# A change to a kernel

A Trainium2 kernel in raw Bass. Each change is traced through the code before it is run; then its result is given, and at the end why.

## The inputs

From the reference program:

~~~python
kernel_name = 'mk_early_fusion_embed_d1_tok_img768_r4_a48635'
~~~

The reference program's inputs, by name, type and shape:

~~~text
x: float32 [64, 3, 64, 64]
x_txt: int32 [64, 32]
fside_BS_position: float32 [64, 32]
fside_BS_age: float32 [64, 32]
itok_BS_0_3: int32 [64, 32]
L0_tok_gamma: float32 [768]
L0_tok_beta: float32 [768]
L0_tok_W_proj: float32 [192, 768]
L0_tok_b_proj: float32 [192]
L0_txt_token_emb: float32 [8000, 192]
L0_txt_seg_emb: float32 [4, 192]
L0_txt_w_age: float32 [1, 191]
L0_txt_b_age: float32 [1, 191]
L0_txt_w0_age: float32 [1, 1]
L0_txt_b0_age: float32 [1, 1]
L0_txt_w_abs: float32 [1, 191]
L0_txt_b_abs: float32 [1, 191]
L0_txt_w0_abs: float32 [1, 1]
L0_txt_b0_abs: float32 [1, 1]
L0_txt_alpha_age: float32 []
L0_txt_alpha_abs: float32 []
L0_txt_alpha_seg: float32 []
L0_attn_bm_in_w: float32 [384, 192]
L0_attn_bm_in_b: float32 [384]
L0_attn_bm_out_w: float32 [192, 192]
L0_attn_bm_out_b: float32 [192]
L0_attn_m_in_w: float32 [768, 192]
L0_attn_m_conv_w: float32 [384, 4]
L0_attn_m_conv_b: float32 [384]
L0_attn_m_xproj_w: float32 [44, 384]
L0_attn_m_dt_w: float32 [384, 12]
L0_attn_m_dt_b: float32 [384]
L0_attn_m_A_log: float32 [384, 16]
L0_attn_m_D: float32 [384]
L0_attn_m_out_w: float32 [192, 384]
L0_attn_ln_g: float32 [192]
L0_attn_ln_b: float32 [192]
L0_ffn_router_w: float32 [8, 192]
L0_ffn_Wg: float32 [8, 768, 192]
L0_ffn_Wu: float32 [8, 768, 192]
L0_ffn_Wd: float32 [8, 192, 768]
~~~

## The kernel

This version passes the check below. Parts that the changes do not touch are left out, as marked.

~~~python
from contextlib import ExitStack
import math
import concourse.bass as bass
from concourse import mybir
F32 = mybir.dt.float32
BF16 = mybir.dt.bfloat16
I32 = mybir.dt.int32
ALU = mybir.AluOpType
ACT = mybir.ActivationFunctionType
AX = mybir.AxisListType
B, L, LI, LT = 64, 48, 16, 32
D, DI, NS, R = 192, 384, 16, 12
KH = D // 2
PD = 768
CB = 8
NCH = B // CB
T = CB * L
NT = T // 128
NC = DI // 128
NG = 4
GN = NS // NG
UD = NG * NC
U2 = 2 * UD
NRING = 4
HALF = GN // 2
AHEAD = 2
KC = 3
EPS = 1e-5
E, HF = 8, 768
# ... lines 30 to 36 stand in the diff
C3 = TWO_PI - C1 - C2
MAGIC = 12582912.0
PI_IN = 3.1415925
class Steps:
    def __init__(self, sem, names):
        self.sem, self.names = sem, names.split()
    def after(self, name, turn):
        return len(self.names) * turn + self.names.index(name) + 1
def wait(eng, sem, value):
    if isinstance(value, int) and value <= 0:
        return
    eng.wait_ge(sem, value)
def build_mamba(nc, a, dram, ident, logits, sem):
    with ExitStack() as ctx:
        def sb(name, shape, dt=F32):
            return ctx.enter_context(nc.sbuf_tensor(name, shape, dt))
        def pb(name, shape, dt=F32):
            return ctx.enter_context(nc.psum_tensor(name, shape, dt))
        ones = sb("ones", [128, 128])
        wxz = sb("wxz", [KH + 1, 2, 2, 2 * DI])
# ... lines 57 to 73 left out
        outb = dtw[0:1, 0:D]
        ln_g = sb("ln_g", [128, D])
        ln_b = sb("ln_b", [128, D])
        rw = sb("rw", [KH, 2, E])
# ... lines 78 to 93 left out
        hst = sb("hst", [128, NT, 6])
        hmv = sb("hmv", [128, NT, 2])
        hrs = sb("hrs", [128, 2, NT])
        h_new = sb("h_new", [128, NT, D])
        x1_new = sb("x1_new", [128, NT, D])
        xT = sb("xT", [KH + 1, 2, CB, L])
# ... lines 100 to 111 left out
        hb = sb("hb", [128, NT, D])
        hb_next = sb("hb_next", [128, NT, D])
        x1 = sb("x1", [128, NT, D])
        h2 = sb("h2", [128, NT, D])
        x3 = sb("x3", [128, NT, D])
        qst = sb("qst", [128, NT, 6])
        qmv = sb("qmv", [128, NT, 2])
        qrs = sb("qrs", [128, 2, NT])
        x3T = turns[0:KH].rearrange("p s t k -> p (s t k)").rearrange("p (k t) -> p k t", k=2)
        spare = yg[:].rearrange("p d o t -> p (d o t)")[:, 0:XW]
        bm_in = ring[0:KH, 0, :, :].rearrange("p n t -> p (n t)")[:, 0:2 * 2 * (D + 1)].rearrange("p (d j k) -> p d j k", d=2, j=2)
        inT = ring[0:KH, 1, :, :].rearrange("p n t -> p (n t)")[:, 0:2 * 2 * DI].rearrange("p (j o) -> p j o", j=2)
        outw = ring[0:KH, 2, :, :].rearrange("p n t -> p (n t)")[:, 0:2 * DI].rearrange("p (j o) -> p j o", j=2)
        bmoT = ring[0:KH, 3, :, :].rearrange("p n t -> p (n t)")[:, 0:2 * D].rearrange("p (j o) -> p j o", j=2)
# ... lines 126 to 130 left out
        py = pb("py", [128, 512])
        states = [pb(f"states{i}", [128, 1024]) for i in range(2)]
        pf = [pb(f"pf{i}", [128, 512]) for i in range(2)]
        pq = pb("pq", [128, 512])
        fold_in = sem("folded_weights_loaded")
        w_in = sem("weights_loaded")
# ... lines 137 to 157 left out
        free = [sem(f"front{i}_freed") for i in range(2)]
# ... lines 159 to 165 left out
        x3_out = sem("x3_stored")
# ... lines 167 to 170 left out
        ds = Steps(sem("dir_act"), "silu x0 exp0 x1 exp1 ln")
        qv = Steps(sem("back_dve"), "stat aggr stat3 aggr3")
        qp = Steps(sem("back_pool"), "norm gain h2 x3")
        qa = Steps(sem("back_act"), "ln rs ln3 rs3")
        FJOBS = [("xT0", 1), ("xT1", 1)]
        for d in range(2):
            x, z = ([(f"xz{d}_{NC * i + o}", 1) for o in range(NC)] for i in range(2))
            rest = [(f"bc{d}", 1)] + [(f"dt{d}_{o}", 1) for o in range(NC)]
            FJOBS += x + rest + z if d == 0 else x + z[:2] + rest + z[2:]
# ... lines 180 to 200 left out
        def alone(eng):
            eng.sem_inc(passes[eng.engine.name], 1)
        def sp_load(sp, c):
            if not isinstance(c, int) or c > 0:
                wait(sp, fp.sem, fp.after("theta", c - 1))
                alone(sp)
                wait(sp, fv.sem, fv.after("pstat", c - 1))
                alone(sp)
                wait(sp, img_ps, c)
                alone(sp)
                wait(sp, rows_in, 64 * c)
                alone(sp)
            sp.dma_start(ids[:], a["ids"][bass.ds(c, 1)].rearrange("a p k -> p (a k)")).then_inc(ids_in, 16)
            sp.dma_start(taus[:], a["taus"][bass.ds(c, 1)].rearrange("a p k -> p (a k)")).then_inc(ids_in, 16)
            sp.dma_start(ptok[:], a["p_tok"][bass.ds(c, 1)].rearrange("a p k -> p (a k)")).then_inc(patch_in, 16)
            sp.dma_start(pT[:].rearrange("p k t -> p (k t)"), a["p_T"][bass.ds(c, 1)].rearrange("a p k -> p (a k)")).then_inc(patch_in, 16)
        def pool_rows(gp, c):
            gp.wait_ge(ids_in, 32 * c + 32)
            wait(gp, fv.sem, fv.after("txt3", c - 1))
            alone(gp)
            for t in range(2):
                gp.indirect_dma_start(tok_rows[:, t, :], None, a["tok_emb"], bass.IndirectOffsetOnAxis(ap=ids[:, t:t + 1], axis=0)).then_inc(rows_in, 16)
                gp.indirect_dma_start(seg_rows[:, t, :], None, a["seg_emb"], bass.IndirectOffsetOnAxis(ap=ids[:, 2 + t:3 + t], axis=0)).then_inc(rows_in, 16)
        def pool_keep(gp, c):
            gp.wait_ge(fv.sem, fv.after("x1", c))
            wait(gp, hb_ok, c)
            gp.tensor_tensor(hb_next[:], h_new[:], ln_b[:].unsqueeze(1).to_broadcast([128, NT, D]), ALU.add).then_inc(hb_next_ok, 1)
        def pool_kept(gp, c):
            gp.wait_ge(hb_next_ok, c + 1)
            wait(gp, qp.sem, qp.after("h2", c - 1))
            alone(gp)
            gp.tensor_copy(hb[:], hb_next[:]).then_inc(hb_ok, 1)
        def act_keep(act, c):
            act.wait_ge(fv.sem, fv.after("x1", c))
            wait(act, qfree, QJ * (c - 1) + 2)
            act.activation(x1[:], x1_new[:], ACT.Copy).then_inc(x1_ok, 1)
        def pe_img(pe, c):
            pe.wait_ge(patch_in, 32 * c + 32)
            wait(pe, qfree, QJ * (c - 2) + 2)
            for k in range(PD // 128):
                mm = pe.matmul(pq[:, 0:D], pT[:, k, :], gw[:, k, :], start=(k == 0), stop=(k == PD // 128 - 1))
            mm.then_inc(img_ps, 1)
        def dve_patch_stats(v, c):
# ... lines 244 to 250 left out
            alone(v)
# ... lines 252 to 254 left out
        def pool_phase(gp, c):
            gp.wait_ge(ids_in, 32 * c + 32)
            wait(gp, fa.sem, fa.after("lin", c - 1))
            alone(gp)
            wait(gp, fv.sem, fv.after("res3", c - 1))
            alone(gp)
# ... lines 261 to 265 left out
            for s in range(2):
                o = gp.tensor_tensor(theta[:, s], theta[:, s], b_tau[:, s, :].unsqueeze(1).to_broadcast([128, 2, D]), ALU.add)
            o.then_inc(fp.sem, 1)
        def whole_turns(eng, c):
            eng.wait_ge(fp.sem, fp.after("theta", c))
            wait(eng, qfull, QJ * (c - 2))
            alone(eng)
# ... lines 273 to 276 left out
            alone(eng)
# ... lines 278 to 293 left out
        def act_sin(act, c):
# ... lines 295 to 305 left out
            act.activation(resid[:, :, :, D - 1:D], theta[:, :, :, D - 1:D], ACT.Copy).then_inc(fa.sem, 1)
        def dve_embed(v, c):
# ... lines 308 to 330 left out
            for t in range(NT):
# ... lines 332 to 336 left out
            alone(v)
            for t in range(NT):
# ... lines 339 to 345 left out
        def dve_x1(v, c):
# ... lines 347 to 349 left out
            if not isinstance(c, int) or c > 0:
                wait(v, full[JOB["xT1"][0]], nfull[JOB["xT1"][0]] * (c - 1) + JOB["xT1"][1] + 1)
            for t in range(NT):
                o = v.tensor_scalar(x1_new[:, t, :], h_new[:, t, :], hmv[:, t, 0:1], hrs[:, 1, t:t + 1], ALU.subtract, ALU.mult)
            o.then_inc(fv.sem, 1)
        def pe_xT(pe, c):
            pe.wait_ge(fv.sem, fv.after("x1", c))
            for k in range(2):
                p = job_start(pe, f"xT{k}", c)
                for t in range(NT):
                    mm = pe.transpose(p[0:KH, 128 * t:128 * t + 128], x1_new[:, t, k * KH:(k + 1) * KH], ident[:])
                mm.then_inc(jsem(f"xT{k}", "full"), 1)
        def act_xT(act, c):
            if not isinstance(c, int) or c > 0:
                wait(act, full[JOB[f"xz1_{2 * NC - 1}"][0]], nfull[JOB[f"xz1_{2 * NC - 1}"][0]] * (c - 1) + JOB[f"xz1_{2 * NC - 1}"][1] + 1)
                wait(act, full[JOB[f"xz1_{2 * NC - 2}"][0]], nfull[JOB[f"xz1_{2 * NC - 2}"][0]] * (c - 1) + JOB[f"xz1_{2 * NC - 2}"][1] + 1)
            for k in range(2):
                p = job_wait(act, f"xT{k}", c)
                act.activation(xT[0:KH, k, :, 0:LI], p[0:KH, 0:128].rearrange("p (b l) -> p b l", b=CB), ACT.Copy)
                o = act.activation(xT[0:KH, k, :, LI:L], p[0:KH, 128:T].rearrange("p (b l) -> p b l", b=CB), ACT.Copy)
                o.then_inc(jsem(f"xT{k}", "free"), 1)
        def pe_xz(pe, c, d, tiles):
            if tiles[0] == 0:
                job_read(pe, "xT1", c)
            for o in tiles:
                p = job_start(pe, f"xz{d}_{o}", c)
                for k in range(2):
                    rows = KH + k
                    mm = pe.matmul(p[:, 0:T], wxz[0:rows, d, k, 128 * o:128 * o + 128], xT[0:rows, k].rearrange("p b l -> p (b l)"), start=(k == 0), stop=(k == 1))
                mm.then_inc(jsem(f"xz{d}_{o}", "full"), 1)
        def act_xz(act, c, d, tiles):
# ... lines 381 to 385 left out
            for o in tiles:
                p = job_wait(act, f"xz{d}_{o}", c)
                if o < NC:
                    out = xc[:, o, :, KC:KC + L]
                    act.activation(out, p[:, 0:T].rearrange("p (b l) -> p b l", b=CB), ACT.Copy)
                    op = act.activation(ea[:, o, :], p[:, 0:T], ACT.Identity, scale=cw[:, o, KC:KC + 1], bias=cb[:, o:o + 1])
                else:
                    op = act.activation(zs[:, d, o - NC, :], p[:, 0:T], ACT.Copy)
                op.then_inc(jsem(f"xz{d}_{o}", "free"), 1)
# ... lines 395 to 408 left out
        def act_silu(act, c, d):
            e = 2 * c + d
            act.preload_act_table_set("silu_and_others")
            if not isinstance(e, int) or e > 0:
# ... lines 413 to 415 left out
                op = act.activation(zs[:, 1 - d], zs[:, 1 - d], ACT.Silu)
            if not isinstance(c, int) or c < NCH:
                act.wait_ge(dv.sem, dv.after("conv2b", e))
                wait(act, y_ok, UD * (e - 1))
                op = act.activation(u[:, d], ea[:], ACT.Silu)
            op.then_inc(ds.sem, 1)
            act.preload_act_table_set("natural_log_exp_and_others")
        def pe_bc(pe, c, d):
            e = 2 * c + d
            pe.wait_ge(ds.sem, ds.after("silu", e))
            p = job_start(pe, f"bc{d}", c)
            for i in range(NC):
                mm = pe.matmul(p[0:2 * NS + R, 0:T], xpw[:, i, :], u[:, d, i, :], start=(i == 0), stop=(i == NC - 1))
            mm.then_inc(jsem(f"bc{d}", "full"), 1)
        def act_bc(act, c, d):
# ... lines 431 to 433 left out
            act.activation(proj[:], p[0:2 * NS + R, 0:T], ACT.Copy).then_inc(jsem(f"bc{d}", "free"), 1)
        def sp_bc(sp, c, d):
            e = 2 * c + d
            job_read(sp, f"bc{d}", c)
            alone(sp)
            for ng in range(NG):
                wait(sp, brep_in[ng], 16 * (e - 1))
                alone(sp)
                wait(sp, crep_in[ng], 16 * (e - 1))
                alone(sp)
            sp.dma_start(dram["bc"][d], proj[0:2 * NS, :]).then_inc(bc_out, 16)
# ... lines 445 to 449 left out
        def act_dt(act, c, d, tiles):
            e = 2 * c + d
            if tiles[0] == 0:
                wait(act, dbu_ok, UD * (e - 1))
                act.wait_ge(ds.sem, ds.after("silu", e))
            for o in tiles:
                p = job_wait(act, f"dt{d}_{o}", c)
                act.activation(dtu[:, d, o, :], p[:, 0:T], ACT.Identity, bias=dtb[:, o:o + 1]).then_inc(jsem(f"dt{d}_{o}", "free"), 1)
            for o in tiles:
                job_read(act, f"dt{d}_{o}", c)
            part = slice(tiles[0], tiles[-1] + 1)
            step = min(tiles[0], 1)
            act.activation(ea[:, part], dtu[:, d, part], ACT.Abs).then_inc(ds.sem, 1)
            act.wait_ge(ds.sem, ds.after(f"x{step}", e))
            act.activation(ea[:, part], ea[:, part], ACT.Exp, scale=-1.0).then_inc(ds.sem, 1)
        def act_log(act, c, d):
            e = 2 * c + d
            act.wait_ge(ds.sem, ds.after("exp1", e))
            act.activation(dt_[:, d], ea[:], ACT.Ln, bias=1.0).then_inc(ds.sem, 1)
        def dve_steps(v, c, d):
            e = 2 * c + d
            v.wait_ge(ds.sem, ds.after("ln", e))
# ... lines 472 to 478 left out
        def sp_spread(sp, c, d, ng, which):
            e = 2 * c + d
            wait(sp, bc_out, 16 * (e + 1))
            alone(sp)
# ... lines 483 to 487 left out
            alone(sp)
            dst, landed, at = (brep, brep_in, 0) if which == "B" else (crep, crep_in, NS)
            src = dram["bc"][d, at + GN * ng:at + GN * ng + GN, :].rearrange("n t -> (n t)").partition_broadcast(128)
# ... lines 491 to 497 left out
        def act_decay(act, c, w):
            d, o, ng = unit(w)
            act.wait_ge(dv.sem, dv.after("dt", 2 * c + d))
            lo = 1 if d == 0 else 0
            src = dt_[:, d, o, :].rearrange("p (b l) -> p b l", b=CB)[:, :, lo:lo + L - 1]
            for i in range(2):
# ... lines 504 to 507 left out
                act.activation(start, zero_cols[:].unsqueeze(2), ACT.Copy)
                for k in range(HALF):
                    n = ng * GN + HALF * i + k
                    op = act.activation(x0[:, k, :, lo:lo + L - 1], src, ACT.Exp, scale=aneg[:, o, n:n + 1])
                op.then_inc(da_ok, 1)
        def pool_input(gp, c, w):
# ... lines 514 to 522 left out
            gp.tensor_tensor(ring[:, w % NRING], dtu[:, d, o, :].unsqueeze(1).to_broadcast([128, GN, T]), brep[:, ng], ALU.mult).then_inc(dbu_ok, 1)
# ... lines 524 to 535 left out
        def pe_sum(pe, c, w):
# ... lines 537 to 540 left out
            for i in range(GN):
                if i % HALF == 0:
                    pe.wait_ge(hc_ok, 2 * U + i // HALF + 1)
                mm = pe.matmul(py[:, 0:T], ident[:], ring[:, w % NRING, i, :], start=(ng == 0 and i == 0), stop=False)
            if ng == NG - 1:
                mm = pe.matmul(py[:, 0:T], skip_diag[:, o, :], u[:, d, o, :], start=False, stop=True)
            mm.then_inc(y_ok, 1)
        def dve_gate(v, c, d, o):
            e = 2 * c + d
            v.wait_ge(ds.sem, ds.after("silu", e + 1))
# ... lines 551 to 553 left out
            for lo, hi in ((0, LI), (LI, L)):
                yv, zv = (x.rearrange("p (b l) -> p b l", b=CB)[:, :, lo:hi] for x in (py[:, 0:T], zs[:, d, o, :]))
                ov = yg[:, d, o, CB * lo:CB * hi].rearrange("p (b l) -> p b l", b=CB)
                op = v.tensor_tensor(ov, yv, zv, ALU.mult)
            op.then_inc(gated, 1)
        def pe_out(pe, c, tiles):
            pe.wait_ge(gated, NC * (2 * c + 2))
            wait(pe, qfree, QJ * c + tiles[0] // 2)
            for t in tiles:
# ... lines 563 to 565 left out
                mm = pe.matmul(pq[:, at:at + D], ones[0:1, :], outb[:], start=False, stop=True)
            mm.then_inc(qfull, 1)
# ... lines 568 to 574 left out
        def dve_stat(v, c):
            v.wait_ge(qfree, QJ * c + 2)
            for t in range(NT):
# ... lines 578 to 580 left out
            alone(v)
            for t in range(NT):
# ... lines 583 to 589 left out
        def norm_h2(eng, c):
            eng.wait_ge(qa.sem, qa.after("rs", c))
            alone(eng)
            for t in range(NT):
# ... lines 594 to 596 left out
            eng.tensor_tensor(h2[:], h2[:], ln_g[:].unsqueeze(1).to_broadcast([128, NT, D]), ALU.mult).then_inc(qp.sem, 1)
# ... lines 598 to 600 left out
        def dve_stat3(v, c):
            v.wait_ge(qp.sem, qp.after("h2", c))
            for t in range(NT):
                o = v.bn_stats(qst[:, t, :], h2[:, t, :])
            o.then_inc(qv.sem, 1)
            v.wait_ge(qv.sem, qv.after("stat3", c))
            alone(v)
            for t in range(NT):
                o = v.bn_aggr(qmv[:, t, :], qst[:, t, :])
            o.then_inc(qv.sem, 1)
        def act_rs3(act, c):
            act.wait_ge(qv.sem, qv.after("aggr3", c))
            act.activation(qrs[:, 0, :], qmv[:, :, 1], ACT.Ln, bias=eps[:]).then_inc(qa.sem, 1)
            act.wait_ge(qa.sem, qa.after("ln3", c))
# ... lines 615 to 621 stand in the diff
                o = eng.tensor_scalar(x3[:, t, :], h2[:, t, :], qmv[:, t, 0:1], qrs[:, 1, t:t + 1], ALU.subtract, ALU.mult)
            o.then_inc(qp.sem, 1)
        def sp_store(sp, c, what):
            if what == "h2":
                sp.wait_ge(qp.sem, qp.after("h2", c))
            else:
                sp.wait_ge(qp.sem, qp.after("x3", c))
# ... lines 629 to 634 stand in the diff
            pe.wait_ge(qp.sem, qp.after("x3", c))
            wait(pe, qfree, QJ * c + 2 + k)
            if k == 0:
                pe.wait_ge(img_sb, min(c + 3, NCH) if isinstance(c, int) else c + 3)
            for t in range(NT):
                mm = pe.transpose(pq[0:KH, 128 * t:128 * t + 128], x3[:, t, k * KH:(k + 1) * KH], ident[:])
            mm.then_inc(qfull, 1)
        def act_x3T(act, c, k):
            act.wait_ge(qfull, QJ * c + 3 + k)
            if k == 0:
                act.wait_ge(fv.sem, fv.after("clamp", min(c + 2, NCH - 1) if isinstance(c, int) else c + 2))
            act.activation(x3T[:, k, :], pq[0:KH, 0:T], ACT.Copy).then_inc(qfree, 1)
        def pe_router(pe, c):
            wait(pe, qfree, QJ * c + 4)
            for t in range(NT):
                for k in range(2):
                    mm = pe.matmul(pq[:, E * t:E * t + E], x3T[:, k, 128 * t:128 * t + 128], rw[:, k, :], start=(k == 0), stop=(k == 1))
            mm.then_inc(qfull, 1)
        def dve_router(v, c):
            v.wait_ge(qfull, QJ * c + QJ)
            v.tensor_copy(logits[:, bass.ds(NT * c, NT), :].rearrange("p t e -> p (t e)"), pq[:, 0:NT * E]).then_inc(qfree, 1)
        block = ctx.enter_context(nc.Block())
        loads = [
# ... lines 658 to 666 left out
            (outb[:], a["outb"]), (ln_g[:], a["ln_g"].partition_broadcast(128)), (ln_b[:], a["ln_b"].partition_broadcast(128)),
            (rw[:].rearrange("p k e -> p (k e)"), a["rw"]),
# ... lines 669 to 672 left out
        def sp_setup(sp):
            for i, (dst, src) in enumerate(loads):
                if len(dst.shape) == 2 and len(src.shape) == 3:
                    src = src.rearrange("p a k -> p (a k)")
                sp.dma_start(dst, src).then_inc(w_in if i >= FOLDED else fold_in, 16)
                if i == FOLDED - 1:
                    sp_load(sp, 0)
        def pool_setup(gp):
            gp.memset(ones[:], 1.0)
            gp.memset(ident[:], 0.0).then_inc(set_pool, 1)
            gp.memset(spare, 0.0).then_inc(set_pool, 1)
            gp.wait_ge(set_pool, 2)
            gp.affine_select(out=ident[:], in_=ident[:], compare_op=ALU.not_equal, fill=1.0, base=0, pattern=[[-1, 128]], channel_multiplier=1).then_inc(set_pool, 1)
        def dve_setup(v):
            v.memset(xc[:].rearrange("p o b l -> p (o b l)"), 0.0)
            v.memset(zero_cols[:], 0.0)
            v.memset(xT[KH:KH + 1].rearrange("p k b l -> p (k b l)"), 1.0)
# ... lines 690 to 697 left out
            v.wait_ge(w_in, LOADED)
            v.tensor_scalar(am[:], alpha[:, 0:2], mask[:], None, ALU.mult)
            v.wait_ge(set_pool, 3)
            for o in range(NC):
                v.tensor_scalar(skip_diag[:, o, :], ident[:], dskip[:, o:o + 1], None, ALU.mult)
# ... lines 703 to 708 left out
        def pe_setup(pe):
            pe.wait_ge(fold_in, 16 * FOLDED)
            i = 0
            for d in range(2):
                for k in range(2):
                    for h in range(2):
                        for j in range(2):
                            mm = pe.matmul(banks[i][0:KH + k, 0:DI], bm_in[:, d, j, KH * k:KH * (k + 1) + k], inT[:, j, DI * h:DI * h + DI], start=(j == 0), stop=(j == 1))
                        mm.then_inc(set_pe, 1)
                        i += 1
            pe.wait_ge(w_in, LOADED)
# ... lines 720 to 727 left out
            for i in range(NC):
                for j in range(2):
                    mm = pe.matmul(banks[i][:, 0:D], outw[:, j, 128 * i:128 * i + 128], bmoT[:, j, :], start=(j == 0), stop=(j == 1))
            mm.then_inc(set_pe, 1)
        def act_setup(act):
            act.preload_act_table_set("natural_log_exp_and_others")
            i = 0
            for d in range(2):
                for k in range(2):
                    for h in range(2):
                        act.wait_ge(set_pe, i + 1)
                        act.activation(wxz[0:KH + k, d, k, DI * h:DI * h + DI], banks[i][0:KH + k, 0:DI], ACT.Copy).then_inc(set_act, 1)
                        i += 1
            act.wait_ge(w_in, LOADED)
            act.activation(aneg[:], aneg[:], ACT.Exp).then_inc(set_act, 1)
            act.wait_ge(set_pe, 9)
            act.activation(proj_sum[:], pf[1][:, 0:D], ACT.Copy)
            act.activation(proj_bias[:], pf[0][:, 0:D], ACT.Copy).then_inc(set_act, 1)
        def act_w2t(act):
            act.wait_ge(set_pe, 10)
            for i in range(NC):
                op = act.activation(w2t[:, i, :], banks[i][:, 0:D], ACT.Copy)
            op.then_inc(set_act, 1)
        def set_up(eng):
# ... lines 752 to 754 left out
            eng.wait_ge(w_in, LOADED)
        FRONT = {0: ["load", "rows"], 1: ["phase"], 3: ["reduce"], 5: ["sin"], 6: ["img"],
# ... lines 757 to 763 left out
        BACK = {2: ["out01"], 3: ["out01_add", "out2"], 4: ["out2_add"], 5: ["rs"], 6: ["h2"],
                8: ["stat3", "rs3"], 9: ["x3"], 15: ["x3T0"], 17: ["x3T0_out", "x3T1"], 19: ["x3T1_out"],
# ... lines 766 to 824 left out
        def early():
            for step in in_order(EARLY, 0, 0):
                if step[0] not in ("load", "rows"):
# ... lines 828 to 842 left out
        def epilogue():
            c = NCH - 1
# ... lines 845 to 847 left out
        def at_start(c):
            return isinstance(c, int) and c == 0
        def at_end(c):
            return isinstance(c, int) and c == NCH - 1
        def run(eng, steps, plan_steps):
            for what, c, k in plan_steps:
                if what in steps:
                    steps[what](eng, c, k)
        def program(eng, steps):
# ... lines 857 to 863 left out
            with eng.Fori(2, NCH - 1) as c:
                run(eng, steps, plan(c, False, False))
            run(eng, steps, plan(NCH - 1, False, True))
            run(eng, steps, epilogue())
        @block.sync
        def _(sp):
            sp_setup(sp)
            sp.wait_ge(set_pool, 3)
            sp.dma_start(dram["x3"][NTOK:NTOK + 128, :], spare).then_inc(filled, 16)
            sp.dma_start(dram["out"][NTOK:NTOK + 128, :], spare[:, 0:D]).then_inc(filled, 16)
            program(sp, {
                "load": lambda e, c, k: sp_load(e, c),
                "h2": lambda e, c, k: sp_store(e, c, "h2"),
                "x3": lambda e, c, k: sp_store(e, c, "x3"),
                "bc_store": lambda e, c, d: sp_bc(e, c, d),
# ... lines 879 to 885 stand in the diff
            pool_setup(gp)
            pool_rows(gp, 0)
            gp.wait_ge(w_in, LOADED)
            program(gp, {
                "rows": lambda e, c, k: pool_rows(e, c),
                "phase": lambda e, c, k: (pool_phase(e, c), None if at_start(c) else whole_turns(e, c)),
                "keep": lambda e, c, k: pool_keep(e, c),
                "kept": lambda e, c, k: pool_kept(e, c),
                "ahead": pool_input,
                "h2": lambda e, c, k: None if at_end(c) else norm_h2(e, c),
                "x3": lambda e, c, k: None if at_end(c) else norm_x3(e, c),
# ... lines 897 to 921 left out
        def _(v):
            dve_setup(v)
            program(v, {
# ... lines 925 to 936 left out
                "x3": lambda e, c, k: norm_x3(e, c) if at_end(c) else None,
# ... lines 938 to 953 left out
                "out01": lambda e, c, k: pe_out(e, c, (0, 1)),
                "out2": lambda e, c, k: pe_out(e, c, (2,)),
                "x3T0": lambda e, c, k: pe_x3T(e, c, 0),
                "x3T1": lambda e, c, k: pe_x3T(e, c, 1),
                "router": lambda e, c, k: pe_router(e, c),
            })
def build_experts(nc, a, dram, ident, logits, sem):
    with ExitStack() as ctx:
        def sb(name, shape, dt=F32):
# ... lines 963 to 969 stand in the diff
        dest_lo = sb("dest_lo", [128, NTT], I32)
        hi = sb("hi", [128, NTT], BF16)
        lo = sb("lo", [128, NTT], BF16)
        col_i = sb("col_i", [128, 128], I32)
        col = sb("col", [128, 128], BF16)
        spare_i = sb("spare_i", [128, 1], I32)
        spare_f = sb("spare_f", [128, 1])
        tri = sb("tri", [128, 128])
        every = sb("every", [128, 128])
        rev_i = sb("rev_i", [128, E], I32)
        rev = sb("rev", [128, E])
        tile_i = sb("tile_i", [128, NJ], I32)
        tile_f = sb("tile_f", [128, NJ])
        tile_b = sb("tile_b", [128, NJ], BF16)
# ... lines 984 to 1006 left out
        is_tile = sb("is_tile", [128, 2, NTT, NJ], BF16)
        id_tile = sb("id_tile", [128, 2, NTT, 2, NJ], BF16)
        is_row = sb("is_row", [128, 2, NTT, 128], BF16)
        empty = sb("empty", [128, NJ])
        token = sb("token", [128, NJ])
        place = sb("place", [128, NJ + 1], I32)
        begun = sb("begun", [128, NJ, E])
        le = sb("le", [128, NJ, E])
        of_tile = sb("of_tile", [128, NJ, E])
        owner_f = sb("owner_f", [1, NJ])
        owner = sb("owner", [1, NJ], I32)
# ... lines 1018 to 1024 stand in the diff
        ys = sb("ys", [128, 2, D])
# ... lines 1026 to 1036 stand in the diff
        rt_a = sem("routing_exp")
        rt_p = sem("routing_counts")
# ... lines 1039 to 1044 stand in the diff
        sg_ok = sem("gate_activated")
        hid_ok = sem("hidden_ready")
        ht_ps = sem("hidden_transposed")
        ht_sb = sem("hidden_turned_ready")
        y_ps = sem("down_done")
        y_sb = sem("rows_ready")
        ix_ok = sem("row_places_ready")
        own_ok = sem("own_weights_picked")
        wt_ok = sem("row_weights_ready")
        y_out = [sem(f"rows_scattered{b}") for b in range(2)]
        passes = {e: sem(f"expert_passes_{e}") for e in ("SP", "Pool")}
        def alone(eng):
            eng.sem_inc(passes[eng.engine.name], 1)
        block = ctx.enter_context(nc.Block())
        KT = HF // 128
        j_all = range(NJ)
        def bc_t(x):
            return x.unsqueeze(2).to_broadcast([128, NTT, E])
        def pool_gather(gp, j, b, r):
            gp.wait_ge(ix_ok, j + 1)
            if not isinstance(j, int):
                alone(gp)
            wait(gp, xt_ps, j - 1)
            if not isinstance(j, int):
                alone(gp)
            wait(gp, wt_ok, j - 1)
            if not isinstance(j, int):
                alone(gp)
            gp.indirect_dma_start(xs[:, b, :], None, dram["x3"], bass.IndirectOffsetOnAxis(ap=yidx[:, r:r + 1], axis=0)).then_inc(xs_in[b], 16)
# ... lines 1074 to 1101 stand in the diff
            for k in range(KT):
                mm = pe.transpose(hps[:, 128 * k:128 * k + 128], hid[:, 128 * k:128 * k + 128], ident[:])
            mm.then_inc(ht_ps, 1)
        def act_hT(act, j, b):
            act.wait_ge(ht_ps, j + 1)
            wait(act, y_ps, j - 1)
            act.activation(hidT[:, b, :], hps[:, 0:HF], ACT.Copy).then_inc(ht_sb, 1)
        def pe_down(pe, j, b, e):
            pe.wait_ge(ht_sb, j + 1)
            wait(pe, y_sb, j)
            for k in range(KT):
                mm = pe.matmul(yps[:, 0:D], hidT[:, b, 128 * k:128 * k + 128], wd[:, bass.ds(e, 1), k, :].rearrange("p a n -> p (a n)"), start=(k == 0), stop=(k == KT - 1))
            mm.then_inc(y_ps, 1)
        def dve_y(v, j, b, n):
            v.wait_ge(y_ps, j + 1)
            wait(v, y_out[b], 16 * n)
            v.wait_ge(wt_ok, j + 1)
            v.tensor_scalar(ys[:, b, :], yps[:, 0:D], yweight[:, b:b + 1], None, ALU.mult).then_inc(y_sb, 1)
        def dve_idx(v, j, b, n, r):
            wait(v, y_out[b], 16 * (n - 1))
# ... lines 1122 to 1128 stand in the diff
            gp.wait_ge(y_sb, j + 1)
            alone(gp)
            wait(gp, y_out[1 - b], 16 * (n + b))
            if not isinstance(n, int):
                alone(gp)
            gp.indirect_dma_start(dram["out"], bass.IndirectOffsetOnAxis(ap=yidx[:, r:r + 1], axis=0), ys[:, b, :], None, compute_op=ALU.add).then_inc(y_out[b], 16)
        def owner_of(pe, j):
            return pe.value_load(owner[0:1, bass.ds(j, 1)], min_val=0, max_val=E - 1)
        rv = Steps(sem("routing_dve"), "max0 eq0 cand0 best0 pick0 left max1 eq1 cand1 best1 pick1 both diff "
                   "totals cum tiles0 tiles1 tiles2 ends starts excl off map s slots slot in_tile at_row in_tile_b at_row_b "
                   "tile0 high0 low0 row0 tile1 high1 low1 row1 den w0 w1 of0 of1 row_w ge sum owner began of_tile empty token token2 place")
        def turn(v, op, name):
            op.then_inc(rv.sem, 1)
            v.wait_ge(rv.sem, rv.after(name, 0))
        def dve_route(v):
            def by_expert(x):
                return x[:].unsqueeze(1).to_broadcast([128, NTT, E])
# ... lines 1146 to 1170 left out
            v.tensor_scalar(hi[:], dest_hi[:], 1.0, None, ALU.add)
            v.tensor_copy(lo[:], dest_lo[:])
            v.tensor_scalar(place[:, NJ:NJ + 1], spare_f[:], -64.0, None, ALU.add).then_inc(mk_v, 1)
            v.wait_ge(mk_v, 3)
            v.wait_ge(rt_p, 1)
            turn(v, v.tensor_copy(totals[:], cnt[:, NTT * E:2 * NTT * E].rearrange("p (t e) -> p e t", e=E)), "totals")
            turn(v, v.tensor_tensor_scan(cum[:].rearrange("p e t -> p (e t)"), carry_on[:].rearrange("p e t -> p (e t)"), totals[:].rearrange("p e t -> p (e t)"), 0.0, ALU.mult, ALU.add), "cum")
            turn(v, v.tensor_scalar(tiles_i[:].unsqueeze(2), cum[:, :, NTT - 1:NTT], 127.0, 128.0, ALU.add, ALU.max), "tiles0")
# ... lines 1179 to 1183 left out
            turn(v, v.scalar_tensor_tensor(cum[:], starts[:].unsqueeze(2).to_broadcast([128, E, NTT]), 128.0, cum[:], ALU.mult, ALU.add), "off")
            turn(v, v.tensor_tensor(slotmap[:], cnt[:, 0:NTT * E].rearrange("p (t e) -> p t e", e=E), cum[:].rearrange("p e t -> p t e"), ALU.add), "map")
            turn(v, v.tensor_tensor(cand2[:], pick[:], slotmap[:].unsqueeze(1).to_broadcast([128, 2, NTT, E]), ALU.mult), "s")
# ... lines 1187 to 1192 left out
            for k in range(2):
                turn(v, v.tensor_tensor(is_tile[:, k], tile_b[:].unsqueeze(1).to_broadcast([128, NTT, NJ]), in_tile_b[:, k].unsqueeze(2).to_broadcast([128, NTT, NJ]), ALU.is_equal), f"tile{k}")
                turn(v, v.tensor_tensor(id_tile[:, k, :, 0, :], is_tile[:, k], hi[:].unsqueeze(2).to_broadcast([128, NTT, NJ]), ALU.mult), f"high{k}")
                turn(v, v.tensor_tensor(id_tile[:, k, :, 1, :], is_tile[:, k], lo[:].unsqueeze(2).to_broadcast([128, NTT, NJ]), ALU.mult), f"low{k}")
                turn(v, v.tensor_tensor(is_row[:, k], col[:].unsqueeze(1).to_broadcast([128, NTT, 128]), at_row_b[:, k].unsqueeze(2).to_broadcast([128, NTT, 128]), ALU.is_equal), f"row{k}")
# ... lines 1198 to 1204 left out
            turn(v, v.tensor_tensor(le[:], tile_f[:].unsqueeze(2).to_broadcast([128, NJ, E]), ends[:].unsqueeze(1).to_broadcast([128, NJ, E]), ALU.is_ge), "ge")
            turn(v, v.tensor_reduce(owner_f[:], le[0:1], AX.X, ALU.add), "sum")
            turn(v, v.tensor_scalar(owner[:], owner_f[:], float(E - 1), None, ALU.min), "owner")
            turn(v, v.tensor_tensor(begun[:], tile_f[:].unsqueeze(2).to_broadcast([128, NJ, E]), starts[:].unsqueeze(1).to_broadcast([128, NJ, E]), ALU.is_ge), "began")
            turn(v, v.tensor_tensor(of_tile[:], begun[:], le[:], ALU.subtract), "of_tile")
            v.wait_ge(rt_t, 1)
            turn(v, v.tensor_scalar(empty[:], cnt[:, 0:NJ], 0.0, spare_f[:], ALU.is_equal, ALU.mult), "empty")
            turn(v, v.tensor_scalar(token[:], cnt[:, 0:NJ], 64.0, -64.0, ALU.mult, ALU.add), "token")
            turn(v, v.tensor_tensor(token[:], cnt[:, NJ:2 * NJ], token[:], ALU.add), "token2")
            turn(v, v.tensor_tensor(place[:, 0:NJ], token[:], empty[:], ALU.add), "place")
        LAST = NJ - 1
        HEAD = 6
        def all_tiles(eng, step, last):
            for j in range(HEAD):
                step(j, j % 2, j // 2, j % 4)
            with eng.Fori(0, (NJ - HEAD - 1) // 4) as i:
                for r in range(4):
                    step(4 * i + HEAD + r, r % 2, 2 * i + (HEAD + r) // 2, (HEAD + r) % 4)
            last(LAST, LAST % 2, LAST // 2, LAST % 4)
# ... lines 1224 to 1242 stand in the diff
        @block.gpsimd
        def _(gp):
            gp.iota(rev_i[:], pattern=[[-1, E]], base=E, channel_multiplier=0)
            gp.iota(tile_i[:], pattern=[[1, NJ]], base=0, channel_multiplier=0)
            gp.iota(col_i[:], pattern=[[1, 128]], base=0, channel_multiplier=0)
            gp.iota(spare_i[:], pattern=[[0, 1]], base=NTOK + 64, channel_multiplier=1)
            gp.iota(dest[:], pattern=[[128 * NT, NCH], [1, NT]], base=0, channel_multiplier=NT)
            gp.memset(every[:], 1.0).then_inc(mk, 1)
            gp.wait_ge(mk, 1)
            gp.affine_select(out=tri[:], in_=every[:], compare_op=ALU.is_gt, fill=0.0, base=0, pattern=[[1, 128]], channel_multiplier=-1).then_inc(mk, 1)
            gp.wait_ge(weights_out, 16 * NCH)
            pool_gather(gp, 0, 0, 0)
            pool_gather(gp, 1, 1, 1)
            def tile(j, b, n, r):
                pool_gather(gp, j + 2, b, (r + 2) % 4)
                if not isinstance(j, int) or j > 0:
# ... lines 1259 to 1264 left out
        def _(act):
            act.wait_ge(rv.sem, rv.after("diff", 0))
# ... lines 1267 to 1277 left out
        def _(v):
# ... lines 1279 to 1281 left out
            def turned(j, b, n):
                dve_weight(v, j, b, n)
                dve_hid(v, j)
                if not isinstance(j, int) or j > 0:
# ... lines 1286 to 1294 left out
        def _(pe):
            pe.wait_ge(mk, 2)
            pe.wait_ge(rv.sem, rv.after("both", 0))
            pe.matmul(cnt[:, 0:NTT * E], tri[:], both[:].rearrange("p t e -> p (t e)"), start=True, stop=True)
            pe.matmul(cnt[:, NTT * E:2 * NTT * E], every[:], both[:].rearrange("p t e -> p (t e)"), start=True, stop=True).then_inc(rt_p, 1)
            for k in range(2):
                pe.wait_ge(rv.sem, rv.after(f"row{k}", 0))
                for t in range(NTT):
                    mm = pe.matmul(cnt[:, 0:2 * NJ], is_row[:, k, t, :], id_tile[:, k, t].rearrange("p a j -> p (a j)"), start=(k == 0 and t == 0), stop=(k == 1 and t == NTT - 1))
            mm.then_inc(rt_t, 1)
            pe.wait_ge(rv.sem, rv.after("owner", 0))
            pe_xT(pe, 0, 0, 1)
# ... lines 1307 to 1313 stand in the diff
                    pe_down(pe, j - 1, 1 - b, owner_of(pe, j - 1))
                if read_next:
                    ahead["expert"] = owner_of(pe, j + 1)
                pe_hT(pe, j)
            for j in range(HEAD):
                pe.wait_ge(w_in[j], 32)
                tile(j, j % 2, j // 2, j % 4)
            for e in range(HEAD, E):
                pe.wait_ge(w_in[e], 32)
            with pe.Fori(0, (NJ - HEAD - 1) // 4) as i:
                for r in range(4):
                    tile(4 * i + HEAD + r, r % 2, 2 * i + (HEAD + r) // 2, 0, read_next=r < 3)
            tile(LAST, 0, LAST // 2, 0, follows=False)
# ... lines 1327 to 1333 stand in the diff
        "bc": nc.dram_tensor("b_c_rows", [2, 2 * NS, T], F32, kind="Internal").ap(),
        "out": out,
    }
    with ExitStack() as ctx:
        def sem(name):
            return ctx.enter_context(nc.semaphore(name))
        ident = ctx.enter_context(nc.sbuf_tensor("ident", [128, 128], F32))
        logits = ctx.enter_context(nc.sbuf_tensor("logits", [128, NTT, E], F32))
        build_mamba(nc, a, dram, ident, logits, sem)
        build_experts(nc, a, dram, ident, logits, sem)
def lay_out(f):
    import numpy as np
    def rows(x, p):
        x = x.reshape(-1, p, *x.shape[1:])
        return np.moveaxis(x, 1, 0).reshape(p, -1)
    patches = f["x"].reshape(B, 3, 4, 16, 4, 16).transpose(0, 2, 4, 3, 5, 1).reshape(NCH, 128, PD)
    def texts(x):
        return x.reshape(NCH, 2, 128)
    xpw = f["L0_attn_m_xproj_w"].T
    row = lambda n: f[n].reshape(1, -1)
    column = lambda n, p: rows(f[n].reshape(-1, 1), p)
    a = {
        "p_tok": patches,
        "p_T": patches.reshape(NCH, 128, PD // 128, 128).transpose(0, 3, 2, 1).reshape(NCH, 128, PD),
        "ids": np.concatenate([texts(f["x_txt"]), texts(f["itok_BS_0_3"])], 1).transpose(0, 2, 1),
        "taus": np.concatenate([texts(f["fside_BS_age"]), texts(f["fside_BS_position"])], 1).transpose(0, 2, 1),
        "tok_emb": f["L0_txt_token_emb"], "seg_emb": f["L0_txt_seg_emb"],
        "w_tau": np.concatenate([f["L0_txt_w_age"], f["L0_txt_w0_age"], f["L0_txt_w_abs"], f["L0_txt_w0_abs"]], 1),
        "b_tau": np.concatenate([f["L0_txt_b_age"], f["L0_txt_b0_age"], f["L0_txt_b_abs"], f["L0_txt_b0_abs"]], 1),
        "alpha": np.stack([f["L0_txt_alpha_age"], f["L0_txt_alpha_abs"], f["L0_txt_alpha_seg"]]).reshape(1, 3),
        "projT": rows(f["L0_tok_W_proj"].T, 128), "tgam": column("L0_tok_gamma", 128), "tbet": column("L0_tok_beta", 128),
        "projb": row("L0_tok_b_proj"),
        "bm_in": rows(np.concatenate([f["L0_attn_bm_in_w"], f["L0_attn_bm_in_b"].reshape(-1, 1)], 1), KH), "inT": rows(f["L0_attn_m_in_w"].T, KH),
        "outw": rows(f["L0_attn_m_out_w"], KH), "bmoT": rows(f["L0_attn_bm_out_w"].T, KH),
        "xpw_bc": rows(xpw[:, R:], 128).reshape(128, NC, 2 * NS), "xpw_dt": rows(xpw[:, :R], 128).reshape(128, NC, R),
        "dtw": f["L0_attn_m_dt_w"].T, "dtb": column("L0_attn_m_dt_b", 128),
        "cw": rows(f["L0_attn_m_conv_w"], 128), "cb": column("L0_attn_m_conv_b", 128),
# ... lines 1371 to 1377 stand in the diff
def kernel(**inputs):
    import numpy as np
    import concourse.bacc as bacc
    from concourse.bass_utils import run_bass_kernel_spmd
    nc = bacc.Bacc("TRN2", target_bir_lowering=False, num_devices=1)
    laid = lay_out({n: np.asarray(x) for n, x in inputs.items()})
    args = {n: nc.dram_tensor(f"in_{n}", laid[n].shape, mybir.dt.from_np(laid[n].dtype), kind="ExternalInput").ap() for n in INPUTS}
    out = nc.dram_tensor("out_tokens", [NTOK + 128, D], F32, kind="ExternalOutput").ap()
    fusion_block(nc, args, out)
    r = run_bass_kernel_spmd(nc, [{f"in_{n}": laid[n] for n in INPUTS}], core_ids=[0])
    y = np.asarray(r.results[0]["out_tokens"])[:NTOK].reshape(NCH, 128, NT, D)
    image = y[:, :, 0].reshape(NCH, CB, LI, D)
    text = y[:, :, 1:].transpose(0, 2, 1, 3).reshape(NCH, CB, LT, D)
    return np.concatenate([image, text], 2).reshape(B, L, D)
~~~

## The check

Each version is built for the chip and then run in the instruction-level simulator with its race detector on. The run must end, and the outputs must be finite and agree with the reference within bounds. A version can fail by a data race, a semaphore race, a deadlock, NaN or inf, wrong values, a read of memory that it has not written, or a refusal by the build. The simulator fills memory that was never written with NaN and refuses most reads of bytes that still belong to an earlier tile. The race detector takes semaphore waits and drains, with what follows from them, as order. Queue order serves between TensorE's matmuls and transposes, except in the row-tile case below; on another engine it does not order a compute instruction's write after an earlier compute instruction's read, whatever the distance. It also counts as data races, when nothing orders them, two engines on one PSUM bank and 32-partition quadrant, reads included; two matmuls from different row tiles of one tiling mode into one bank and quadrant; and two Pool instructions in which different Q7 cores both read or both write the same 16 partitions, the cores being counted from each operand's start partition. A wait on an engine's compute instruction covers its earlier compute instructions. Most reads of SBUF or PSUM bytes last written under another tensor's name are refused, padding included.

## Change 1, to the kernel above

~~~diff
--- before.py
+++ after.py
@@ -30,7 +30,8 @@
 NTOK = B * L
 NTT = NTOK // 128
 NJ = 2 * NTT + E - 1
-XW = D + E
+XR = 256
+XW = XR + E
 TWO_PI = 2 * math.pi
 C1 = 6.28125
 C2 = 0.0019350051879882812
@@ -615,7 +616,7 @@
             act.activation(qrs[:, 1, :], qrs[:, 0, :], ACT.Exp, scale=-0.5).then_inc(qa.sem, 1)
         def norm_x3(eng, c):
             eng.wait_ge(qa.sem, qa.after("rs3", c))
-            wait(eng, x3_out, 16 * c)
+            wait(eng, x3_out, 32 * c)
             wait(eng, qfull, QJ * (c - 1) + 4)
             alone(eng)
             for t in range(NT):
@@ -629,6 +630,8 @@
             alone(sp)
             rows, src, done = (dram["out"], h2, h2_out) if what == "h2" else (dram["x3"][:, 0:D], x3, x3_out)
             sp.dma_start(rows_of(rows, c), src[:]).then_inc(done, 16)
+            if what == "x3":
+                sp.dma_start(rows_of(dram["x3"][:, D:XR], c), x3[:, :, 128:D]).then_inc(x3_out, 16)
         def rows_of(table, c):
             return table[0:NTOK, :].rearrange("(c p t) d -> c p t d", c=NCH, t=NT)[bass.ds(c, 1)].rearrange("a p t d -> p (a t) d")
         def pe_x3T(pe, c, k):
@@ -879,7 +882,7 @@
                 "spread": lambda e, c, k: sp_spread(e, c, *k),
             })
             sp.wait_ge(h2_out, 16 * NCH)
-            sp.wait_ge(x3_out, 16 * NCH)
+            sp.wait_ge(x3_out, 32 * NCH)
             sp.wait_ge(filled, 32)
         @block.gpsimd
         def _(gp):
@@ -963,7 +966,8 @@
             return ctx.enter_context(nc.sbuf_tensor(name, shape, dt))
         def pb(name, shape, dt=F32):
             return ctx.enter_context(nc.psum_tensor(name, shape, dt))
-        w13 = sb("w13", [KH, E, 2, 2 * HF])
+        w13 = sb("w13", [128, E, 2 * HF])
+        rest = sb("rest", [128, 2, HF])
         wd = sb("wd", [128, E, HF // 128, D])
         dest = sb("dest", [128, NTT], I32)
         dest_hi = sb("dest_hi", [128, NTT], I32)
@@ -1018,7 +1022,7 @@
         wt = [sb(f"wt{k}", [128, NTT]) for k in range(2)]
         row_w = sb("row_w", [128, NTT, E])
         xs = sb("xs", [128, 2, XW])
-        xsT = sb("xsT", [KH, 2, 2, 128])
+        xsT = sb("xsT", [128, 2, 2, 128])
         act_g = sb("act_g", [128, HF])
         hid = sb("hid", [128, HF])
         hidT = sb("hidT", [128, 2, HF])
@@ -1026,11 +1030,12 @@
         yidx = sb("yidx", [128, 4], I32)
         own_w = sb("own_w", [128, 2, E])
         yweight = sb("yweight", [128, 2])
-        gu = pb("gu", [128, 2 * HF])
+        gu = pb("gu", [128, 2048])
+        gate_up = [gu[:, 1024 * i:1024 * i + HF] for i in range(2)]
         hps = pb("hps", [128, 1024])
         xps = pb("xps", [128, 512])
         yps = pb("yps", [128, 512])
-        cnt = pb("cnt", [128, 512])
+        cnt = yps
         w_in = [sem(f"expert{e}_loaded") for e in range(E)]
         mk = sem("masks_made")
         mk_v = sem("masks_made_dve")
@@ -1039,6 +1044,7 @@
         rt_t = sem("tokens_by_slot")
         weights_out = sem("token_weights_stored")
         xs_in = [sem(f"slot_tile_loaded{b}") for b in range(2)]
+        rest_in = [sem(f"rest_weights_loaded{b}") for b in range(2)]
         xt_ps = sem("slot_tile_transposed")
         xt_sb = sem("slot_tile_ready")
         gu_ok = sem("gate_up_done")
@@ -1074,28 +1080,39 @@
         def pe_xT(pe, j, b, n):
             pe.wait_ge(xs_in[b], 16 * n)
             wait(pe, xt_sb, j)
-            for k in range(2):
-                mm = pe.transpose(xps[0:KH, 128 * k:128 * k + 128], xs[:, b, KH * k:KH * k + KH], ident[:])
-            mm.then_inc(xt_ps, 1)
+            pe.transpose(xps[:, 0:128], xs[:, b, 0:128], ident[:])
+            pe.transpose(xps[:, 128:256], xs[:, b, 128:XR], ident[:]).then_inc(xt_ps, 1)
         def act_xT(act, j, b):
             act.wait_ge(xt_ps, j + 1)
             wait(act, gu_ok, j - 1)
-            act.activation(xsT[:, b].rearrange("p k t -> p (k t)"), xps[0:KH, 0:256], ACT.Copy).then_inc(xt_sb, 1)
-        def pe_gu(pe, j, b, e):
+            act.activation(xsT[:, b].rearrange("p k t -> p (k t)"), xps[:, 0:256], ACT.Copy).then_inc(xt_sb, 1)
+        def sp_rest(sp, j, b):
+            wait(sp, gu_ok, j - 1)
+            if not isinstance(j, int):
+                alone(sp)
+            e = sp.value_load(owner[0:1, bass.ds(j, 1)], min_val=0, max_val=E - 1)
+            sp.dma_start(rest[:, b, :], a["w13_rest"][:, bass.ds(e, 1), :].rearrange("p a n -> p (a n)")).then_inc(rest_in[b], 16)
+        def pe_gu(pe, j, b, n, e):
             pe.wait_ge(xt_sb, j + 1)
             wait(pe, hid_ok, j)
-            for n in range(3):
-                for k in range(2):
-                    mm = pe.matmul(gu[:, 512 * n:512 * n + 512], xsT[:, b, k, :], w13[:, bass.ds(e, 1), k, 512 * n:512 * n + 512].rearrange("p a n -> p (a n)"), start=(k == 0), stop=(k == 1))
+            pieces = ((0, 512), (512, HF))
+            for i in range(2):
+                for lo, hi in pieces:
+                    pe.matmul(gate_up[i][:, lo:hi], xsT[:, b, 0, :], w13[:, bass.ds(e, 1), HF * i + lo:HF * i + hi].rearrange("p a n -> p (a n)"), start=True, stop=False)
+            pe.wait_ge(rest_in[b], 16 * (n + 1))
+            for lo, hi in pieces:
+                for i in range(2):
+                    rows = slice(64 * i, 64 * i + 64)
+                    mm = pe.matmul(gate_up[i][:, lo:hi], xsT[rows, b, 1, :], rest[rows, b, lo:hi], start=False, stop=True)
             mm.then_inc(gu_ok, 1)
         def act_gate(act, j):
             act.wait_ge(gu_ok, j + 1)
             wait(act, hid_ok, j)
-            act.activation(act_g[:], gu[:, 0:HF], ACT.Silu).then_inc(sg_ok, 1)
+            act.activation(act_g[:], gate_up[0], ACT.Silu).then_inc(sg_ok, 1)
         def dve_hid(v, j):
             v.wait_ge(sg_ok, j + 1)
             wait(v, ht_ps, j)
-            v.tensor_tensor(hid[:], act_g[:], gu[:, HF:2 * HF], ALU.mult).then_inc(hid_ok, 1)
+            v.tensor_tensor(hid[:], act_g[:], gate_up[1], ALU.mult).then_inc(hid_ok, 1)
         def pe_hT(pe, j):
             pe.wait_ge(hid_ok, j + 1)
             wait(pe, ht_sb, j)
@@ -1122,7 +1139,7 @@
             v.tensor_copy(yidx[:, r:r + 1], place[:, bass.ds(j, 1)]).then_inc(ix_ok, 1)
         def dve_weight(v, j, b, n):
             v.wait_ge(xs_in[b], 16 * n + 16)
-            v.tensor_tensor(own_w[:, b, :], xs[:, b, D:XW], of_tile[:, bass.ds(j, 1), :].rearrange("p a e -> p (a e)"), ALU.mult).then_inc(own_ok, 1)
+            v.tensor_tensor(own_w[:, b, :], xs[:, b, XR:XW], of_tile[:, bass.ds(j, 1), :].rearrange("p a e -> p (a e)"), ALU.mult).then_inc(own_ok, 1)
             v.wait_ge(own_ok, j + 1)
             v.tensor_reduce(yweight[:, b:b + 1], own_w[:, b, :], AX.X, ALU.add).then_inc(wt_ok, 1)
         def pool_y(gp, j, b, n, r):
@@ -1224,19 +1241,28 @@
         @block.sync
         def _(sp):
             def weights(e):
-                sp.dma_start(w13[:, e].rearrange("p k n -> p (k n)"), a["w13"][:, e, :]).then_inc(w_in[e], 16)
+                sp.dma_start(w13[:, e], a["w13"][:, e, :]).then_inc(w_in[e], 16)
                 sp.dma_start(wd[:, e].rearrange("p k n -> p (k n)"), a["wd"][:, e, :]).then_inc(w_in[e], 16)
             weights(0)
             weights(1)
             sp.wait_ge(rv.sem, rv.after("row_w", 0))
-            rows = dram["x3"][0:NTOK, D:XW].rearrange("(c p t) e -> c p t e", c=NCH, t=NT)
+            rows = dram["x3"][0:NTOK, XR:XW].rearrange("(c p t) e -> c p t e", c=NCH, t=NT)
             for c in range(NCH):
                 sp.dma_start(rows[c], row_w[:, NT * c:NT * c + NT, :]).then_inc(weights_out, 16)
+            sp.wait_ge(rv.sem, rv.after("owner", 0))
+            sp_rest(sp, 0, 0)
+            sp_rest(sp, 1, 1)
             weights(2)
             for b in range(2):
                 sp.wait_ge(xs_in[b], 16)
             for e in range(3, E):
                 weights(e)
+            for j in range(2, HEAD):
+                sp_rest(sp, j, j % 2)
+            with sp.Fori(0, (NJ - HEAD - 1) // 4) as i:
+                for r in range(4):
+                    sp_rest(sp, 4 * i + HEAD + r, r % 2)
+            sp_rest(sp, LAST, LAST % 2)
             for b in range(2):
                 sp.wait_ge(y_out[b], 16 * (NJ // 2 + 1 - b))
             sp.wait_ge(xs_in[1], 16 * ((NJ + 1) // 2))
@@ -1307,7 +1333,7 @@
             ahead = {}
             def tile(j, b, n, r, follows=True, read_next=False):
                 e = ahead.pop("expert") if ahead else owner_of(pe, j)
-                pe_gu(pe, j, b, e)
+                pe_gu(pe, j, b, n, e)
                 if follows:
                     pe_xT(pe, j + 1, 1 - b, n + 1 + b)
                 if not isinstance(j, int) or j > 0:
@@ -1327,7 +1353,7 @@
             pe_down(pe, LAST, 0, owner_of(pe, LAST))
 INPUTS = ["p_tok", "p_T", "ids", "taus", "tok_emb", "seg_emb", "w_tau", "b_tau", "alpha", "projT", "tgam", "tbet", "projb",
           "bm_in", "inT", "outw", "bmoT", "xpw_bc", "xpw_dt", "dtw", "dtb", "cw", "cb", "dskip", "a_log",
-          "outb", "ln_g", "ln_b", "rw", "w13", "wd"]
+          "outb", "ln_g", "ln_b", "rw", "w13", "w13_rest", "wd"]
 def fusion_block(nc, a, out):
     dram = {
         "x3": nc.dram_tensor("x3_scratch", [NTOK + 128, XW], F32, kind="Internal").ap(),
@@ -1371,7 +1397,8 @@
         "dskip": column("L0_attn_m_D", 128), "a_log": rows(f["L0_attn_m_A_log"], 128),
         "outb": row("L0_attn_bm_out_b"), "ln_g": row("L0_attn_ln_g"), "ln_b": row("L0_attn_ln_b"),
         "rw": rows(f["L0_ffn_router_w"].T, KH),
-        "w13": np.stack([f["L0_ffn_Wg"], f["L0_ffn_Wu"]], 1).reshape(E, 2, HF, 2, KH).transpose(4, 0, 3, 1, 2).reshape(KH, E, 4 * HF),
+        "w13": np.stack([f["L0_ffn_Wg"], f["L0_ffn_Wu"]], 1)[..., 0:128].transpose(3, 0, 1, 2).reshape(128, E, 2 * HF),
+        "w13_rest": np.stack([f["L0_ffn_Wg"], f["L0_ffn_Wu"]], 1)[..., 128:D].transpose(1, 3, 0, 2).reshape(128, E, HF),
         "wd": f["L0_ffn_Wd"].reshape(E, D, HF // 128, 128).transpose(3, 0, 2, 1).reshape(128, E, (HF // 128) * D),
     }
     return {n: np.ascontiguousarray(x) for n, x in a.items()}
~~~

### Trace

1. The hunks, in the diff's order.
- `XR = 256`, `XW = XR + E` = 264. This touches `spare`, `x3_scratch` rows and `xs`.
- `norm_x3` waits `32 * c`, `sp_store` adds a second x3 DMA into columns 192:256, and the final wait is `32 * NCH`.
- `w13` becomes [128, 8, 1536], and `rest` [128, 2, 768] is new.
- `xsT` takes 128 partitions. `gu` is 2048 wide with `gate_up` views, and `cnt = yps`.
- `rest_in[2]` is new.
- `pe_xT`, `act_xT`, `pe_gu`, `act_gate` and `dve_hid` are rewritten, and `sp_rest` is new.
- `dve_weight` and the `row_w` store move to columns XR:XW.
- SP waits for `owner` and issues every `sp_rest`.
- `pe_gu` receives `n`. The input `w13_rest` and the layouts of both weight arrays are changed.

2. Row layout. The first DMA writes columns 0:192 from `x3`; the second writes 192:256 from `x3[:, :, 128:D]`, which is 64 columns. Source and destination are both [128, 3, 64]. Columns 128:256 of a row therefore hold x[128:192] twice, and 256:264 come from `row_w`. Are the 128 padding rows covered to column 264? `spare` is the first XW columns of `yg`, indexed by d, o and t: 2·3·384 = 2304 columns, and `gp.memset(spare, 0.0)` fills 264. The store `dram["x3"][NTOK:NTOK + 128, :]` writes the full width. Every gathered byte has a writer.

3. `x3_out`. Each chunk now adds 32. `norm_x3` at c=1 waits 32, at c=4 waits 128, and at c=7 waits 224. Can increments of two chunks mix? Chunk c's stores follow `qp` "x3" of c, which follows the wait for all 32·c earlier increments, so nothing of a later chunk can fill the count. The rewrite of `x3` thus waits for both DMA reads. At the end 32·8 = 256 is exactly the total, and it precedes the end of that block.

4. SBUF. `w13` was 8·2·1536·4 = 98304 bytes per partition and is now 49152; `rest` adds 6144, `xs` 512. The total shrinks, so space is not in question.

5. PSUM. `gu` is 2048·4 = 8 KiB, four banks; `hps` two, `xps` one, `yps` one. That makes eight of eight, since the separate `cnt` bank is gone. `gate_up[0]` is columns 0:768 (banks 0 and 1 of `gu`), and `gate_up[1]` is 1024:1792 (banks 2 and 3). Each piece, 0:512 or 512:768, stays in one bank.

6. `cnt = yps`. Could `pe_down` of tile 0 overwrite counts that DVE still reads? The last printed DVE reads of `cnt` are "empty", "token" and "token2", before "place". `dve_idx` copies `place` and increments `ix_ok`; `pool_gather` waits `ix_ok`; `pe_xT` waits `xs_in`; `pe_gu`, the gate, the hidden tile and `pe_hT` follow, then `pe_down` waits `ht_sb`. That chain orders the bank. The first matmul there has start=True, and the name of the memory is the same. Closed.

7. Transposes. `xs[:, b, 0:128]` and `xs[:, b, 128:XR]` are [128, 128] with a [128, 128] identity; they fill `xps[:, 0:256]` on all 128 partitions. `act_xT` reads exactly that into `xsT[:, b]`, 2·128 columns. The increment is on the second transpose, which covers the first.

8. Weights. The stack is [E, 2, HF, D]. `w13` takes 0:128 and transposes to [128, E, 2, HF], so gate is at 0:768 and up at 768:1536, as `HF * i + lo` reads it. `w13_rest` transposes to [2, 64, E, HF], so partitions 0:64 are gate and 64:128 are up for inputs 128:192. `xsT[:, b, 1, :]` holds x[128:192] on partitions 0:64 and again on 64:128. Row slice 64·i thus pairs with `gate_up[i]`, and the sum is the full 192-term product.

9. Accumulation. The four K=128 matmuls have start=True in four different banks, so none clears another's bits. The four K=64 matmuls have start=False on the same columns and add. The Trainium skill's PSUM page says that the first matmul clears bits over its whole 2 KiB bank, and here each bank has one group.

10. Row tiles. Do rows 0:64 and rows 64:128 meet in one bank? The sequence is gate bank 0, up bank 2, gate bank 1, up bank 3: row tile 0 only writes banks 0 and 1, row tile 64 only banks 2 and 3. Operand start partitions 0 and 64 agree between `xsT` and `rest`. The earlier K=128 matmuls into those banks span the whole array, a different tiling mode, so they are not a second row tile of the 64-row mode. The skill's TensorE page says matmuls start and end in program order, so `gu_ok` on the last one covers the other three.

11. Readers of `gu`. ACT reads banks 0 and 1 after `gu_ok`; DVE reads 2 and 3 after `sg_ok`. PE's next writes wait `hid_ok >= j`. No two engines share a bank unordered, and columns 768:1024 are never read.

12. `rest` and `rest_in`. Tiles 0 and 1 load slots 0 and 1 without a wait. Tile 2 waits `gu_ok >= 1`, so tile 0 has finished with slot 0. A middle trip, i=3, r=2: j=20, wait 19, slot 0; tiles 0..18 are done. PE waits 16·(10+1) = 176, with n = 2·3 + (6+2)//2 = 10. The last: j=54, slot 0, wait 53, PE waits 16·28 = 448; slot 0 serves 28 tiles. Can DMA j+2 help satisfy the wait for j? It is issued only after `gu_ok >= j+1`, that is after PE passed that wait. Loop coverage is 0, 1, then 2..5, 6..53 in 12 trips of 4, then 54.

13. `owner` on SP. `value_load` follows `sp.wait_ge(rv.sem, rv.after("owner", 0))`, and "owner" is the last write of that tensor. The index is within 0..7, and both DMA sides are [128, 768].

14. Deadlock. SP's queue is row stores, owner, rest 0 and 1, expert 2, `xs_in` waits, experts 3..7, rest 2. The "owner" turn needs no SP increment in the printed lines: it stands before `rt_t` and "place". Tile 0 needs rest 0, expert 0 and the gather, all ahead of SP's wait for `gu_ok >= 1`. PE's waits for experts 2..7 depend on DMAs issued before rest 2, except that the `xs_in` waits stand between; the gathers of tiles 0 and 1 need `ix_ok` and `weights_out`, neither of which needs a later SP instruction. After that SP at tile j waits for tile j-2, while PE needs rest j only at tile j. No cycle forms.

15. Names. `lo` and `hi` in `pe_gu` are local loop names and leave the `hi` and `lo` tensors of `dve_route` alone. `rest` in the Mamba builder is another scope. `INPUTS` includes `w13_rest`, so the DRAM tensor exists. `own_w` still multiplies eight columns, XR:XW.

16. Weighing. No fault survives. The riskiest new access is the pair of row-tiled accumulations beside each other; `gate_up = [gu[:, 1024 * i:1024 * i + HF] for i in range(2)]` keeps their banks apart. The second risk, the shared `cnt` bank, closes through `gp.wait_ge(ix_ok, j + 1)`. What stays open is the builder's handling of 64-row tiles after a full-array group. The forecast is that the version passes.

Verdict before the run: it passes the check (chance of passing: 86 in 100).

### Result

The version passed the check. It also gave the right result on a Trainium2 chip.

## Why change 1 passed

A near version was refused by the build:

~~~text
AssertionError: matmul: the stationary operand (lhsT) lowers to [[400, 128], [0, 2], [1, 64]], which must be a [K, M] pattern with exactly one free dimension (got 3 dims including the partition dim); slice or rearrange lhsT so its free dims merge (the compiler back end: "RHS AP can only have one free dimension")
  line 1366, in fusion_block: build_experts(nc, a, dram, ident, logits, sem)
  line 1317, in build_experts: @block.tensor
  line 1329, in _: pe_xT(pe, 0, 0, 1)
  line 1081, in pe_xT: pe.transpose(xps[:, 128:256], xs[:, b, 128:D].unsqueeze(1).to_broadcast([128, 2, D - 128]), ident[:]).then_inc(xt_ps, 1)
~~~

From that version to this one (the hunks that bear on the fault; 3 others are left out):

~~~diff
--- before.py
+++ after.py
@@ -31,5 +31,6 @@
 NTT = NTOK // 128
 NJ = 2 * NTT + E - 1
-XW = D + E
+XR = 256
+XW = XR + E
 TWO_PI = 2 * math.pi
 C1 = 6.28125
@@ -616,5 +617,5 @@
         def norm_x3(eng, c):
             eng.wait_ge(qa.sem, qa.after("rs3", c))
-            wait(eng, x3_out, 16 * c)
+            wait(eng, x3_out, 32 * c)
             wait(eng, qfull, QJ * (c - 1) + 4)
             alone(eng)
@@ -630,4 +631,6 @@
             rows, src, done = (dram["out"], h2, h2_out) if what == "h2" else (dram["x3"][:, 0:D], x3, x3_out)
             sp.dma_start(rows_of(rows, c), src[:]).then_inc(done, 16)
+            if what == "x3":
+                sp.dma_start(rows_of(dram["x3"][:, D:XR], c), x3[:, :, 128:D]).then_inc(x3_out, 16)
         def rows_of(table, c):
             return table[0:NTOK, :].rearrange("(c p t) d -> c p t d", c=NCH, t=NT)[bass.ds(c, 1)].rearrange("a p t d -> p (a t) d")
@@ -1079,5 +1082,5 @@
             wait(pe, xt_sb, j)
             pe.transpose(xps[:, 0:128], xs[:, b, 0:128], ident[:])
-            pe.transpose(xps[:, 128:256], xs[:, b, 128:D].unsqueeze(1).to_broadcast([128, 2, D - 128]), ident[:]).then_inc(xt_ps, 1)
+            pe.transpose(xps[:, 128:256], xs[:, b, 128:XR], ident[:]).then_inc(xt_ps, 1)
         def act_xT(act, j, b):
             act.wait_ge(xt_ps, j + 1)
~~~

The change could most easily have broken in the second transpose of `pe_xT`. The paired K=64 matmuls read `xsT[rows, b, 1, :]` at partitions 0:64 and at 64:128, so columns 128:192 of each gathered row must appear on both halves.

The near version made that copy inside the operand: `xs[:, b, 128:D].unsqueeze(1).to_broadcast([128, 2, D - 128])`. The message shows it lowering to [[400, 128], [0, 2], [1, 64]]. A step of 0 and a step of 1 do not merge, so two free dimensions remain. The rule, from the message, is that the stationary operand must be a [K, M] pattern with exactly one free dimension.

The passing version makes the copy in DRAM. `XR = 256` widens the row, and `sp.dma_start(rows_of(dram["x3"][:, D:XR], c), x3[:, :, 128:D])` writes x[128:192] again at columns 192:256. The operand is then the plain slice `xs[:, b, 128:XR]`, 128 contiguous elements in one free dimension.

The extra DMA doubles the count per chunk, and `wait(eng, x3_out, 32 * c)` keeps `x3` from being rewritten before both reads land. The row-tiled pairs stay apart because tile 0 writes banks 0 and 1 of `gu` and tile 64 writes banks 2 and 3.

The trace in hindsight. Steps 2, 7 and 8 carry the result: the duplicated columns, the [128, 128] slice, and the pairing with `rest`. Step 7 did not ask how many free dimensions the stationary operand may have, which is what refused the near version; its plain slice meets that rule anyway. The recounts hold: 32·7 = 224, 16·11 = 176 and 16·28 = 448. The result settles step 16's open doubt, 64-row tiles accumulating after a full-array group, in the simulator and on the chip for this kernel. Step 2 took the shape of `yg`, whose declaration is left out, from its uses; step 6 relied on partly omitted DVE lines.

To carry over. When a matmul or transpose operand is changed to repeat data, write out its lowered pattern: the stationary operand may have one free dimension, and a step-0 dimension beside another one breaks that. If the copy is moved into an added DMA, recount every wait on that DMA's semaphore.
